# Splitting the value projection into per-tile halves across two slots, on the tensor and scalar engines

A Trainium2 kernel in raw Bass, reviewed for correctness before it was run.

## The reference

~~~python
import numpy as np
import jax
import jax.numpy as jnp
def _softmax(x, axis=-1):
    return jax.nn.softmax(x, axis=axis)
def _gelu(x):
    return jax.nn.gelu(x, approximate=True)
def _silu(x):
    return jax.nn.silu(x)
def _sigmoid(x):
    return jax.nn.sigmoid(x)
def _layernorm(x, axis=-1, eps=1e-05):
    m = jnp.mean(x, axis=axis, keepdims=True)
    v = jnp.var(x, axis=axis, keepdims=True)
    return (x - m) / jnp.sqrt(v + eps)
def _scatter_add(tgt, idx, src, axis=0):
    return tgt.at[idx].add(src)
def _segment_sum(src, seg, n):
    return jax.ops.segment_sum(src, seg, n)
kernel_name = 'mk_seq_preln_d1_jaxref_r8_dd3721'
def setup_inputs(seed: int=0):
    np.random.seed(seed)
    _w = jnp.asarray
    def _L0_attn_setup():
        import jax, jax.numpy as jnp
        import numpy as np
        B, L, D_IN, D_OUT, H, WIN = (1, 256, 128, 128, 16, 64)
        D_H = D_OUT // H
        key = jax.random.key(seed)
        ks = jax.random.split(key, 5)
        s = 0.02
        return {'x': jax.random.normal(ks[0], (B, L, D_IN), dtype=jnp.float32), 'Wq': jax.random.normal(ks[1], (D_IN, D_OUT), dtype=jnp.float32) * s, 'Wk': jax.random.normal(ks[2], (D_IN, D_OUT), dtype=jnp.float32) * s, 'Wv': jax.random.normal(ks[3], (D_IN, D_OUT), dtype=jnp.float32) * s, 'Wo': jax.random.normal(ks[4], (D_OUT, D_IN), dtype=jnp.float32) * s}
    _L0_attn_in = _L0_attn_setup()
    def _L0_ffn_setup():
        import jax, jax.numpy as jnp
        import numpy as np
        TOP_K = 2
        CAPACITY_FACTOR = 1.0
        key = jax.random.key(seed)
        ks = jax.random.split(key, 4)
        sl, bs, hs, ffn, E = (256, 8, 128, 512, 8)
        x = jax.random.normal(ks[0], (sl, bs, hs), dtype=jnp.float32)
        w_router = jax.random.normal(ks[1], (hs, E), dtype=jnp.float32) * 0.02
        w1 = jax.random.normal(ks[2], (E, hs, ffn), dtype=jnp.float32) * 0.02
        w2 = jax.random.normal(ks[3], (E, ffn, hs), dtype=jnp.float32) * 0.02
        bias = jnp.zeros((1, 1, hs), dtype=jnp.float32)
        return {'x': x, 'w_router': w_router, 'w1': w1, 'w2': w2, 'bias': bias}
    _L0_ffn_in = _L0_ffn_setup()
    _d = {'L0_attn_x': _L0_attn_in['x'], 'L0_attn_Wq': _L0_attn_in['Wq'], 'L0_attn_Wk': _L0_attn_in['Wk'], 'L0_attn_Wv': _L0_attn_in['Wv'], 'L0_attn_Wo': _L0_attn_in['Wo'], 'L0_ffn_w_router': _L0_ffn_in['w_router'], 'L0_ffn_w1': _L0_ffn_in['w1'], 'L0_ffn_w2': _L0_ffn_in['w2'], 'L0_ffn_bias': _L0_ffn_in['bias']}
    _x0 = _d['L0_attn_x']
    _d['L0_attn_x'] = jax.random.normal(jax.random.fold_in(jax.random.key(seed), 1), (8, 1024, 128), dtype=_x0.dtype)
    del _x0
    return _d
def reference(L0_attn_x, L0_attn_Wq, L0_attn_Wk, L0_attn_Wv, L0_attn_Wo, L0_ffn_w_router, L0_ffn_w1, L0_ffn_w2, L0_ffn_bias):
    def _L0_attn_ref(x, Wq, Wk, Wv, Wo):
        import jax, jax.numpy as jnp
        import numpy as np
        B, L, D_IN, D_OUT, H, WIN = (1, 256, 128, 128, 16, 64)
        D_H = D_OUT // H
        Bx, Lx, _ = x.shape
        W = min(WIN, Lx)
        scale = D_H ** (-0.5)
        def split_heads(t):
            return t.reshape(Bx, Lx, H, D_H).transpose(0, 2, 1, 3)
        q = split_heads(x @ Wq)
        k = split_heads(x @ Wk)
        v = split_heads(x @ Wv)
        offsets = jnp.arange(W) - (W - 1)
        idx = jnp.arange(Lx)[:, None] + offsets[None, :]
        invalid = idx < 0
        idx = jnp.clip(idx, 0, Lx - 1)
        k_win = jnp.take(k, idx, axis=2)
        v_win = jnp.take(v, idx, axis=2)
        scores = jnp.einsum('bhld,bhlwd->bhlw', q, k_win) * scale
        scores = jnp.where(invalid[None, None, :, :], -jnp.inf, scores)
        attn = jax.nn.softmax(scores, axis=-1)
        ctx = jnp.einsum('bhlw,bhlwd->bhld', attn, v_win)
        ctx = ctx.transpose(0, 2, 1, 3).reshape(Bx, Lx, D_OUT)
        return ctx @ Wo
    def _L0_ffn_ref(x, w_router, w1, w2, bias):
        import jax, jax.numpy as jnp
        import numpy as np
        TOP_K = 2
        CAPACITY_FACTOR = 1.0
        sl, bs, hs = x.shape
        E = w_router.shape[1]
        xf = x.reshape(-1, hs)
        T = xf.shape[0]
        capacity = int(CAPACITY_FACTOR * TOP_K * T / E)
        scores = jax.nn.softmax(xf @ w_router, axis=-1)
        expert_weights, top_experts = jax.lax.top_k(scores, TOP_K)
        flat_e = top_experts.reshape(-1)
        flat_w = expert_weights.reshape(-1)
        N = flat_e.shape[0]
        order = jnp.argsort(flat_e, stable=True)
        bin_ids = flat_e[order]
        tpe = jnp.zeros((E,), jnp.int32).at[flat_e].add(1)
        starts = jnp.cumsum(tpe) - tpe
        offsets = jnp.arange(N) - starts[bin_ids]
        valid = offsets < capacity
        slot = jnp.where(valid, bin_ids * capacity + offsets, E * capacity)
        src = order // TOP_K
        xb = jnp.zeros((E * capacity + 1, hs), x.dtype).at[slot].set(xf[src])
        xb = xb[:-1].reshape(E, capacity, hs)
        h = jax.nn.gelu(jnp.einsum('ech,ehf->ecf', xb, w1))
        y = jnp.einsum('ecf,efh->ech', h, w2).reshape(E * capacity, hs)
        yv = jnp.where(valid[:, None], y[jnp.minimum(slot, E * capacity - 1)], 0.0)
        out = jnp.zeros((T, hs), x.dtype).at[src].add(flat_w[order][:, None] * yv)
        return out.reshape(sl, bs, hs) + bias
    x = L0_attn_x
    x = x + _L0_attn_ref(_layernorm(x, axis=-1), L0_attn_Wq, L0_attn_Wk, L0_attn_Wv, L0_attn_Wo)
    x = x + _L0_ffn_ref(_layernorm(x, axis=-1), L0_ffn_w_router, L0_ffn_w1, L0_ffn_w2, L0_ffn_bias)
    return x
_drawn_inputs = setup_inputs
def setup_inputs(seed=0):
    import zlib
    import numpy as np
    out = dict(_drawn_inputs(seed))
    spreads = {'L0_ffn_bias': (0.0, 0.1)}
    factors = {'L0_attn_Wq': 8.0,
     'L0_attn_Wk': 8.0,
     'L0_attn_Wv': 8.0,
     'L0_attn_Wo': 7.971,
     'L0_ffn_w_router': 5.303,
     'L0_ffn_w1': 4.756,
     'L0_ffn_w2': 4.689}
    for name, (base, spread) in spreads.items():
        noise = np.random.default_rng([zlib.crc32(name.encode()), seed]).standard_normal(out[name].shape)
        drawn = base * np.exp(spread * noise) if base else spread * noise
        out[name] = jnp.asarray(drawn.astype(out[name].dtype))
    for name, factor in factors.items():
        out[name] = (out[name] * factor).astype(out[name].dtype)
    return out
~~~

## The kernel before

This version passed the check below.

Parts that the change does not touch are left out, as marked.

~~~python
import concourse.bass as bass
from concourse import mybir
from contextlib import ExitStack
F32 = mybir.dt.float32
F32R = mybir.dt.float32r
BF16 = mybir.dt.bfloat16
I32 = mybir.dt.int32
U32 = mybir.dt.uint32
ALU = mybir.AluOpType
ACT = mybir.ActivationFunctionType
AX = mybir.AxisListType
BATCH, SEQ, D = 8, 1024, 128
H, DH, WIN = 16, 8, 64
E, TOPK, F = 8, 2, 512
T = BATCH * SEQ
CAP = TOPK * T // E
P = 128
NTILE = T // P
TILES = SEQ // P
PAIRS = TILES // 2
NPAIR = NTILE // 2
BLK = WIN
HP = H // 2
QUADS = 4
HQ = H // QUADS
HALF = P // 2
UNIT = 2 * 512
STRIP = 32
ROW = D + E + 1
SPP = CAP // P
NEG = -1.0e30
EPS = 1e-5
MAGIC = float(0x5F3759DF)
LOWEST = -104.0
FC = F // P
START = 2
CHUNKS = SPP // 4
ADDED = 16 * 4 * CHUNKS // 2
LN_STEPS = 15
ROUTE_STEPS = 2 + 10 + 3 + 6
COUNTS_READ = 2 + 10 + 3 + 2
MASKS = 19
LATE = 25
def moe_block_kernel(nc, x, wq, wk, wv, wo, w_router, w1, w2, bias, out):
    ctx = ExitStack()
    with ctx:
        def sb(name, shape, dt=F32):
            return ctx.enter_context(nc.sbuf_tensor(name, shape, dt))
        def ps(name, shape):
            return ctx.enter_context(nc.psum_tensor(name, shape, F32))
        def sem(name):
            return ctx.enter_context(nc.semaphore(name))
        slots_dram = nc.dram_tensor("slots_dram", (E * CAP, ROW), F32, kind="Internal").ap()
# ... lines 54 to 117 left out
        with nc.sbuf_tensor("empty_rows", [P, SPP, ROW], F32) as empty_rows:
# ... lines 119 to 129 left out
        ATT, LOGITS, COUNTS, MAXIMA = 128, 256, 256, 384
# ... lines 131 to 207 left out
        def _(sp):
# ... lines 209 to 216 left out
            for two in range(2):
                for j in range(HP):
                    at = two * HP + 4 * (j // 2 % 2) + 2 * (j // 4) + j % 2
                    sp.dma_start(wo_sb[at * DH:(at + 1) * DH, :], wo4[two, j]).then_inc(ld_w, 16)
            sp.dma_start(bias_sb[:, :], bias.rearrange("a b d -> (a b) d").to_broadcast([P, D])).then_inc(ld_w, 16)
            sp.dma_start(x_sb[:, 16:NTILE, :], xr[:, 16:NTILE, :]).then_inc(ld_x[1], 16)
# ... lines 223 to 273 left out
        def _(pool):
            pool.memset(ident[:, :], 0.0).then_inc(c_pool, 1)
            pool.memset(headmask[:, :], float(DH) ** -0.5).then_inc(c_pool, 1)
            pool.memset(window[:, :, :], 0.0).then_inc(c_pool, 1)
            pool.memset(before[:, :], 1.0).then_inc(c_pool, 1)
# ... lines 279 to 281 left out
            pool.affine_select(out=headmask[:, :], in_=headmask[:, :], compare_op=ALU.is_ge, fill=0.0, base=0,
                               pattern=[[-DH, H]], channel_multiplier=1).then_inc(c_pool, 1)
            pool.wait_ge(c_pool, 6)
            pool.affine_select(out=headmask[:, :], in_=headmask[:, :], compare_op=ALU.is_ge, fill=0.0,
                               base=DH - 1, pattern=[[DH, H]], channel_multiplier=-1).then_inc(c_pool, 1)
            for half in range(2):
                rows = slice(half * BLK, half * BLK + BLK)
                pool.wait_ge(c_pool, 7 + 6 * half)
                for w in range(3):
                    if w == 0:
                        pool.memset(window[rows, w, 0:BLK], NEG).then_inc(c_pool, 1)
                    else:
                        pool.affine_select(out=window[rows, w, 0:BLK], in_=window[rows, w, 0:BLK],
# ... lines 295 to 299 left out
            pool.wait_ge(c_pool, MASKS)
            pool.memset(v_sb[:, :, :, :, 2 * DH:], 1.0).then_inc(c_ones, 1)
            def late_constants():
                pool.affine_select(out=before[:, :], in_=before[:, :], compare_op=ALU.is_gt, fill=0.0, base=0,
# ... lines 304 to 312 left out
                pool.iota(empty_rows[:, :, ROW - 1].bitcast(I32), pattern=[[1, SPP]], base=T,
                          channel_multiplier=SPP).then_inc(c_pool, 1)
            def send_tile(rows, j, k, slots=slot_id):
                pool.indirect_dma_start(
                    out=slots_dram,
                    out_offset=bass.IndirectOffsetOnAxis(ap=slots[:, k, j:j + 1].bitcast(U32), axis=0),
                    in_=rows[:, j, :],
                    in_offset=None, bounds_check=E * CAP - 1, oob_is_err=False).then_inc(s_scat, 16)
            def send(rows, slots):
                for j in range(TILES):
                    for k in range(2):
                        send_tile(rows, j, k, slots)
            def leave(n, early=False):
                pool.wait_ge(s_x2, 2 * n + 2)
# ... lines 327 to 335 left out
            def sends(b, t, half):
                if (t, half) == ((4, 0) if b < BATCH - 1 else (3, 0)):
                    pool.wait_ge(s_send, START + 16 * (b - 1))
                    pool.sem_inc(s_turn_pool, 1)
                for n, turn in enumerate(this + following if b < BATCH - 1 else at_last):
                    if turn == (t, half) and t >= 3:
                        send_tile(send_rows, n // 2, n % 2)
# ... lines 343 to 349 left out
            def slot(b, t, first=False, second=False):
                for half in range(2):
                    pool.wait_ge(s_scoresT, 2 * (b * TILES + t) + half + 1)
                    if t % 2 == 1 and half == 1 and not (first and t == 1):
                        leave(b * PAIRS + (t - 3) // 2, early=first and t < 5)
                    if not (first or second):
                        sends(b, t, half)
                    if (t, half) == (1, 1) and b > 2:
# ... lines 358 to 401 left out
        def _(act):
            def normed(n):
                b, p = n // PAIRS, n % PAIRS
                if n == 0:
                    act.wait_ge(s_ln_first, 1)
                else:
                    act.wait_ge(s_ln, 1 if b == 0 else max(b, 2))
                if n >= 2:
                    act.wait_ge(s_xnT, n - 1)
                for s in range(2):
                    last = nc.scalar.activation(xn[:, p % 2, s, :], x_sb[:, 2 * n + s, :], ACT.Identity,
                                                bias=ln1[:, b % 2, 0, 2 * p + s:2 * p + s + 1],
                                                scale=ln1[:, b % 2, 1, 2 * p + s:2 * p + s + 1])
                last.then_inc(s_xn, 1)
            def normed_again(b, h):
                act.wait_ge(s_ln, b + 2)
                act.wait_ge(s_send, START + 16 * (b - 1))
                for t in range(4 * h, 4 * h + 4):
                    last = nc.scalar.activation(rows_sb[:, t, 0:D], x_sb[:, (b - 1) * TILES + t, :], ACT.Identity,
                                                bias=ln2[:, t:t + 1], scale=rs_y[:, t:t + 1])
                last.then_inc(s_xn2, 1)
            def normed_T(n, p, bank=proj_ps):
                act.wait_ge(s_xnT, n + 1)
                nc.scalar.copy(xnT[:, BLK + p * 2 * P:BLK + (p + 1) * 2 * P], bank[:, 0:2 * P]).then_inc(s_xnT_sb, 1)
            def queries(n, p, bank=proj_ps):
                act.wait_ge(s_qk, n + 1)
                if n >= 2:
                    act.wait_ge(s_fill, 4 * n - 4)
                for h in range(HQ):
                    nc.scalar.activation(qbd[:, p % 2, :, :, h, :].rearrange("p s b q -> p (s b) q"),
                                         bank[:, 0:2 * P].rearrange("p (c q) -> p c q", q=BLK), ACT.Copy,
                                         scale=quadmask[:, h:h + 1])
            def keys(n, p, bank=proj_ps):
                for gp in range(2):
                    last = nc.scalar.activation(kT[:, gp, BLK + p * 2 * P:BLK + (p + 1) * 2 * P],
                                                bank[:, 2 * P:4 * P], ACT.Copy, scale=evenodd[:, gp:gp + 1])
                last.then_inc(s_k_sb, 1)
            def values(n, p, bank=proj_ps):
                act.wait_ge(s_v, n + 1)
                def put(out_rows, rows, ring, first, count, tile):
                    out_v = v_sb[out_rows, ring, first:first + 2 * count - 1:2, :, 0:2 * DH]
                    in_v = bank[rows, tile * P:(tile + count) * P].rearrange("p (t j c) -> p t j c", t=count, c=2 * DH)
                    return nc.scalar.activation(out_v, in_v, ACT.Copy)
                low, high = slice(0, BLK), slice(BLK, P)
                put(slice(0, P), slice(0, P), p, 1, 2, 0)
                put(high, low, p, 0, 2, 0)
                put(low, high, p, 2, 1, 0)
                put(low, high, (p + 1) % PAIRS, 0, 1, 1).then_inc(s_v_sb, 1)
            def exps(g, gp):
                act.wait_ge(s_scoresT, 2 * g + gp + 1)
                nc.scalar.activation(probsT[:, gp].rearrange("p b k h q -> p (b k h q)"),
                                     sT_ps[:, gp].rearrange("p b c -> p (b c)"), ACT.Exp).then_inc(s_exp, 1)
            def weighted_out(g):
                act.wait_ge(s_pv, 2 * g + 2)
                nc.scalar.copy(u_sb[:, :, :].rearrange("p i q -> p (i q)"), u_ps[:, :]).then_inc(s_u, 1)
            def context_T(g):
                act.wait_ge(s_ctxT, g + 1)
                nc.scalar.copy(ctxT[:, :], tail_ps[:, 0:P]).then_inc(s_ctxT_sb, 1)
            def normed_again_T(b, h):
                act.wait_ge(s_xn2T, 2 * (b - 1) + h + 1)
                nc.scalar.copy(xn2T[:, h, :], o_ps[:, :]).then_inc(s_xn2T_sb, 1)
            def normed_last():
                act.wait_ge(s_ln, BATCH + 2)
                act.wait_ge(s_send, START + 16 * (BATCH - 1))
                for t in range(6):
                    last = nc.scalar.activation(rows_sb[:, t, 0:D], x_sb[:, (BATCH - 1) * TILES + t, :], ACT.Identity,
                                                bias=ln2[:, t:t + 1], scale=rs_y[:, t:t + 1])
                    if t in (3, 5):
                        last.then_inc(s_xn2, 1)
            def normed_last_T(part, tiles, bank):
                act.wait_ge(s_xn2T, 2 * (BATCH - 1) + part + 1)
                cols = slice(tiles[0] % 4 * P, (tiles[-1] % 4 + 1) * P)
                nc.scalar.copy(xn2T[:, tiles[0] // 4, cols], bank[:, cols]).then_inc(s_xn2T_sb, 1)
            def gate_exps(g):
                act.wait_ge(s_shift, g + 1)
                nc.scalar.activation(r_ex[:, :, :], r_sh[:, :, :], ACT.Exp).then_inc(s_rexp, 1)
            def slot(b, t, first=False, last=False):
                g = b * TILES + t
                if t == 5 and not first:
                    normed_again_T(b, 0)
                exps(g, 0)
                if t == 7 and not first:
                    gate_exps(b - 1)
                if not (first and t == 0):
                    weighted_out(g - 1)
                if t % 2 == 0 and (t < 4 or not last):
                    normed_T(b * PAIRS + (t + 4) // 2, (t + 4) // 2 % PAIRS)
                if t % 2 == 1 and (t < 5 or not last):
                    queries(b * PAIRS + (t + 3) // 2, (t + 3) // 2 % PAIRS)
                if t == 4 and not first:
                    normed_again(b, 0)
                if t == 5 and not first:
                    normed_again_T(b, 1)
                exps(g, 1)
                if t % 2 == 1 and (t < 5 or not last):
                    keys(b * PAIRS + (t + 3) // 2, (t + 3) // 2 % PAIRS)
                if t == 4 and not first:
                    normed_again(b, 1)
                if t % 2 == 1 and (t < 7 or not last):
                    values(b * PAIRS + (t + 1) // 2, (t + 1) // 2 % PAIRS)
                if t == 0 or t in (4, 6) and not last:
                    normed(b * PAIRS + (t + 6) // 2)
                if t == 3 and not last:
                    normed(b * PAIRS + 4)
                if not (first and t == 0):
                    context_T(g - 1)
            normed(0)
            normed_T(0, 0)
            act.wait_ge(c_dve, 1)
            queries(0, 0)
            keys(0, 0)
            act.wait_ge(c_dve, 2)
            act.wait_ge(c_ones, 1)
            values(0, 0, o_ps)
            normed(1)
            normed_T(1, 1, u_ps)
            queries(1, 1, u_ps)
            keys(1, 1, u_ps)
            normed(2)
            for t in range(TILES):
                slot(0, t, first=True)
            for b in range(1, BATCH - 1):
                for t in range(TILES):
                    slot(b, t)
            for t in range(TILES):
                slot(BATCH - 1, t, last=True)
            weighted_out(NTILE - 1)
            context_T(NTILE - 1)
            normed_last()
            normed_last_T(0, range(0, 4), proj_ps)
            normed_last_T(1, range(4, 6), o_ps)
            normed_last_T(2, range(6, 8), u_ps)
            gate_exps(BATCH - 1)
            def slots_hi(q, c):
                act.wait_ge(f_xT, q + 1)
                nc.scalar.activation(xT_hl[:, c % 2, 0, :], slotsT_ps, ACT.Copy).then_inc(f_xT_hi, 1)
            def experts(ee, last=False):
                for c in range(2 * CHUNKS):
                    q = ee * 2 * CHUNKS + c
                    for f in range(FC):
                        act.wait_ge(f_h, q * FC + f + 1)
                        nc.scalar.activation(hT[:, c % 2, f, :], hidden_ps[f], ACT.Gelu_apprx_tanh).then_inc(f_gelu, 1)
                    if not (last and c == 2 * CHUNKS - 1):
                        slots_hi(q + 1, c + 1)
            slots_hi(0, 0)
            with act.Fori(0, E // 2 - 1) as ee:
                experts(ee)
            experts(E // 2 - 1, last=True)
        @block.vector
        def _(dve):
            class Chain:
# ... lines 553 to 557 left out
                def wait(self):
                    dve.wait_ge(self.done, self.base + self.steps)
            def tile_stats(at, tile):
                return nc.vector.bn_stats(stats[:, at, :], x_sb[:, bass.ds(tile, 1), :].rearrange("p o d -> p (o d)"))
            def norms(chain, lo, hi, steps):
                m, v, y, a, d = mean[:, lo:hi], veps[:, lo:hi], rs_y[:, lo:hi], rs_a[:, lo:hi], diff[:, lo:hi]
                for step in steps:
# ... lines 565 to 585 left out
                    elif step % 3 == 1:
                        chain.mark(nc.vector.tensor_tensor(out=a, in0=a, in1=v, op=ALU.mult))
                    else:
                        chain.mark(nc.vector.scalar_tensor_tensor(out=y, in0=a, scalar=1.5, in1=y,
                                                                  op0=ALU.add, op1=ALU.mult))
            def keep_norms(chain, lo, seq):
                chain.wait()
                nc.vector.scalar_tensor_tensor(out=ln1[:, seq % 2, 0, :], in0=mean[:, lo:lo + TILES], scalar=-1.0,
                                               in1=rs_y[:, lo:lo + TILES], op0=ALU.mult, op1=ALU.mult)
                return nc.vector.tensor_copy(ln1[:, seq % 2, 1, :], rs_y[:, lo:lo + TILES])
            def part_max(u):
                dve.wait_ge(s_fill, u + 1)
# ... lines 598 to 613 left out
            def normalise(g):
                dve.wait_ge(s_uT, g + 1)
                o = o_ps[:, :].rearrange("p (j c) -> p j c", c=STRIP)
                nc.vector.reciprocal(rden[:, :], o[:, :, 2 * DH]).then_inc(d_rden, 1)
                dve.wait_ge(d_rden, g + 1)
                for par in range(2):
                    q = slice(par * BLK, (par + 1) * BLK)
                    last = nc.vector.tensor_tensor(out=ctx_sb[q, :, par, :].rearrange("p b (j d) -> p b j d", d=DH),
                                                   in0=o[q, :, par * DH:(par + 1) * DH].rearrange("p (b j) d -> p b j d", b=2),
                                                   in1=rden[q, :].rearrange("p (b j) -> p b j", b=2).unsqueeze(3).to_broadcast([BLK, 2, HP, DH]),
                                                   op=ALU.mult)
                last.then_inc(s_ctx, 1)
# ... lines 626 to 633 left out
            def pick(chain, k, part):
# ... lines 635 to 642 left out
                elif part == "equal":
                    if k == 0:
                        chain.mark(nc.vector.tensor_scalar(r_t[:, :, :], r_sh[:, :, :], 0.0, None, ALU.is_equal))
                    else:
                        chain.mark(nc.vector.tensor_tensor(out=r_t[:, :, :], in0=r_pos[:, :, :], in1=over_e,
                                                           op=ALU.is_equal))
# ... lines 649 to 766 left out
            def gap(b, t, half, chain, first):
                g = b * TILES + t
                if half == 0 and not (first and t < 3) or g == NTILE - 1:
                    at = g - 3 + half
                    dve.wait_ge(s_x2, at + 1)
                    done = tile_stats(at % TILES, at)
                    if t == 2 or half == 1:
# ... lines 774 to 786 left out
            def small(b, t, half, chain, route, old_route, first=False, last=False):
# ... lines 788 to 792 left out
                if (t, half) in steps:
# ... lines 794 to 796 left out
                    if steps[t, half][1] == LN_STEPS:
                        if first:
                            done = keep_norms(chain, 0, 1)
                        if ahead:
                            dve.wait_ge(s_xn, b * PAIRS + PAIRS)
                            done = keep_norms(chain, TILES, b)
                        if not first:
# ... lines 804 to 839 left out
            def slot(b, t, chain, route, old_route, first=False, last=False):
                g = b * TILES + t
                ahead = t + 1 < TILES or not last
                part_max(2 * g + 1)
                gap(b, t, 0, chain, first)
# ... lines 845 to 855 left out
                shifts(2 * g + 1)
                if ahead:
                    part_max(2 * g + 2)
                gap(b, t, 1, chain, first)
                small(b, t, 1, chain, route, old_route, first, last)
                if not (first and t == 0):
                    normalise(g - 1)
                if ahead:
                    shifts(2 * g + 2)
            def sequence(b, old_route, first=False, last=False):
# ... lines 866 to 869 left out
                assert chain.steps == LN_STEPS + (b == BATCH - 1)
                assert old_route is None or old_route.steps == ROUTE_STEPS
                return None if first else route
            old_route = None
            for b in range(BATCH):
# ... lines 875 to 925 left out
            def gated(ee, q, c):
                r = c // CHUNKS
                dve.wait_ge(f_y, q + 1)
                if c < 2:
                    dve.wait_ge(f_added, START + 2 * ee)
                else:
                    dve.wait_ge(f_add[c % 2], 16 * 4 * (ee * CHUNKS + c // 2))
                gate = xg[:, r, (c % CHUNKS) * 4:(c % CHUNKS) * 4 + 4, bass.ds(D + 2 * ee + r, 1)]
# ... lines 934 to 943 left out
                    if c == 7 and not last:
                        split_weights(2 * ee + 2, 0)
                    if c > 0:
                        gated(ee, q - 1, c - 1)
                    elif not first:
                        gated(ee - 1, q - 1, 2 * CHUNKS - 1)
                if last:
                    gated(ee, ee * 2 * CHUNKS + 2 * CHUNKS - 1, 2 * CHUNKS - 1)
            split_weights(0, 0)
            slots_lo(0, 0)
            experts(0, first=True)
            with dve.Fori(1, E // 2 - 1) as ee:
                experts(ee)
            experts(E // 2 - 1, last=True)
        @block.tensor
        def _(pe):
            mm = nc.tensor.matmul
            def normed_T(n, p, bank=proj_ps):
                pe.wait_ge(s_xn, n + 1)
                for s in range(2):
                    last = nc.tensor.transpose(bank[:, s * P:(s + 1) * P], xn[:, p % 2, s, :], ident[:, :])
                last.then_inc(s_xnT, 1)
            def query_key(n, p, bank=proj_ps):
                pe.wait_ge(s_xnT_sb, n + 1)
                pair = xnT[:, BLK + p * 2 * P:BLK + (p + 1) * 2 * P]
                mm(bank[:, 0:2 * P], wq_sb[:, :], pair, start=True, stop=True)
                mm(bank[:, 2 * P:4 * P], wk_sb[:, :], pair, start=True, stop=True).then_inc(s_qk, 1)
            def values(n, p, bank=proj_ps):
                for s in range(2):
                    at = BLK + (2 * p + s) * P
                    last = mm(bank[:, s * P:(s + 1) * P], xnT[:, at:at + P], wv_sb[:, :], start=True, stop=True)
                last.then_inc(s_v, 1)
            def fill(t, gp):
                for b in range(2):
                    half = slice(b * HALF, (b + 1) * HALF)
                    if t == 0:
                        for blk in range(2):
                            mm(sT_ps[:, gp, b, blk * 2 * P:(blk + 1) * 2 * P], window[half, blk, :],
                               onehot[half, :].unsqueeze(1).to_broadcast([HALF, HQ, BLK]),
                               start=(blk == 0), stop=True, skip_group_check=(blk > 0))
                    else:
                        mm(sT_ps[:, gp, b, :], window[half, 1, :],
                           onehot[half, :].unsqueeze(1).to_broadcast([HALF, 2 * HQ, BLK]), start=True, stop=True)
                for blk in range(2):
                    at = (2 * t + blk) * BLK
                    for b in range(2):
                        rows = slice(b * HALF, (b + 1) * HALF)
                        last = mm(sT_ps[:, gp, b, blk * 2 * P:(blk + 1) * 2 * P], kT[rows, gp, at:at + P],
                                  qbd[rows, t // 2 % 2, t % 2, blk, :, :].rearrange("p h q -> p (h q)"),
                                  start=False, stop=True, skip_group_check=True)
                last.then_inc(s_fill, 1)
            def maxima_T(u):
                pe.wait_ge(s_kmax, u + 1)
                for i in range(4):
                    last = mm(maxima_ps[u % 2][STRIP * i:STRIP * (i + 1), MAXIMA:MAXIMA + P], kmax[:, u % 2, :], ident[:, :],
                              start=True, stop=True)
                last.then_inc(s_maxT, 1)
            def shifted(u):
                pe.wait_ge(s_moving, u + 1)
                for b in range(2):
                    rows = slice(b * HALF, (b + 1) * HALF)
                    last = mm(sT_ps[:, u % 2, b, :], ones[rows, :], moving[rows, u % 2, :, :].rearrange("p c q -> p (c q)"),
                              start=False, stop=True, skip_group_check=True)
                last.then_inc(s_scoresT, 1)
            def weighted(t, gp):
                for blk in range(2):
                    for c in range(4):
                        b, p2 = c // 2, c % 2
                        last = mm(u_ps[STRIP * c:STRIP * (c + 1), (2 * blk + gp) * P:(2 * blk + gp + 1) * P],
                                  v_sb[:, t // 2, 2 * (t % 2) + blk, 4 * b + 2 * gp + p2, :],
                                  probsT[:, gp, b, blk, 2 * p2:2 * p2 + 2, :].rearrange("p h q -> p (h q)"),
                                  start=True, stop=True)
                last.then_inc(s_pv, 1)
            def weighted_T(g):
                pe.wait_ge(s_u, g + 1)
                for i in range(4):
                    last = nc.tensor.transpose(o_ps[:, i * P:(i + 1) * P], u_sb[:, i, :], ident[:, :])
                last.then_inc(s_uT, 1)
            def context_T(g):
                pe.wait_ge(s_ctx, g + 1)
                for blk in range(2):
                    last = mm(tail_ps[:, blk * BLK:(blk + 1) * BLK], ctx_sb[:, blk, :, :].rearrange("p h c -> p (h c)"),
                              fold[:, :], start=True, stop=True)
                last.then_inc(s_ctxT, 1)
            def project(g):
                last = mm(tail_ps[:, ATT:ATT + D], ctxT[:, :], wo_sb[:, :], start=True, stop=True)
                last.then_inc(s_att, 1)
            def normed_again_T(b, h):
                pe.wait_ge(s_xn2, 2 * (b - 1) + h + 1)
                for i in range(4):
                    last = nc.tensor.transpose(o_ps[:, i * P:(i + 1) * P], rows_sb[:, 4 * h + i, 0:D],
                                               ident[:, :])
                last.then_inc(s_xn2T, 1)
            def normed_last_T(part, tiles, bank):
                if part < 2:
                    pe.wait_ge(s_xn2, 2 * (BATCH - 1) + part + 1)
                else:
                    pe.wait_ge(s_xn2_last, 1)
                for i in tiles:
                    last = nc.tensor.transpose(bank[:, i % 4 * P:(i % 4 + 1) * P], rows_sb[:, i, 0:D], ident[:, :])
                last.then_inc(s_xn2T, 1)
            def router_last(part, tiles):
                pe.wait_ge(s_xn2T_sb, 2 * (BATCH - 1) + part + 1)
                for i in tiles:
                    last = mm(tail_ps[:, LOGITS + i * E:LOGITS + (i + 1) * E], xn2T[:, i // 4, (i % 4) * P:(i % 4 + 1) * P],
                              wr_sb[:, :], start=True, stop=True)
                return last
            def router(b, tiles):
                pe.wait_ge(s_xn2T_sb, 2 * (b - 1) + 1 + max(tiles) // 4)
                for i in tiles:
                    last = mm(tail_ps[:, LOGITS + i * E:LOGITS + (i + 1) * E], xn2T[:, i // 4, (i % 4) * P:(i % 4 + 1) * P],
                              wr_sb[:, :], start=True, stop=True)
                return last
            def counts(g, bank=tail_ps):
                pe.wait_ge(s_sel, g + 1)
                sel = r_sel[:, :, :].rearrange("p t e -> p (t e)")
                W = (TILES + 1) * E
                mm(bank[:, COUNTS:COUNTS + W], before[:, :], sel, start=True, stop=False)
                for back in range(1, TILES + 1):
                    last = mm(bank[:, COUNTS + back * E:COUNTS + W], ones[:, :], sel[:, 0:W - back * E],
                              start=False, stop=(back == TILES))
                return last
            def slot(b, t, first=False, last=False):
                g = b * TILES + t
                ahead = t + 1 < TILES or not last
                done, left = not (first and t == 0), not (first and t < 2)
                shifted(2 * g)
                if done:
                    pe.wait_ge(s_exp, 2 * g)
                    weighted((t - 1) % TILES, 1)
                if left:
                    pe.wait_ge(s_ctxT_sb, g - 1)
                    if t == 6 and not first:
                        router(b, range(4, 8)).then_inc(s_lg, 1)
                    if t == 1 and b > 1:
                        counts(b - 2).then_inc(s_pos, 1)
                    project(g - 2)
                if t == 5 and not first:
                    pe.wait_ge(s_xn2T_sb, 2 * (b - 1) + 1)
                maxima_T(2 * g + 1)
                if t % 2 == 1 and (t < 5 or not last):
                    query_key(b * PAIRS + (t + 3) // 2, (t + 3) // 2 % PAIRS)
                if t % 2 == 0 and (t < 4 or not last):
                    n = b * PAIRS + (t + 4) // 2
                    pe.wait_ge(s_v_sb, n - 1)
                    pe.wait_ge(s_k_sb, n)
                    normed_T(n, (t + 4) // 2 % PAIRS)
                pe.wait_ge(s_exp, 2 * g + 1)
                if ahead:
                    if t % 2 == 1:
                        pe.wait_ge(s_k_sb, b * PAIRS + (t + 1) // 2 + 1)
                    fill((t + 1) % TILES, 0)
                if t == 5 and not first:
                    pe.wait_ge(s_negmax, 2 * g + 2)
                    normed_again_T(b, 1)
                shifted(2 * g + 1)
                if t % 2 == 0:
                    pe.wait_ge(s_v_sb, b * PAIRS + t // 2 + 1)
                if done:
                    pe.wait_ge(s_u, g)
                weighted(t, 0)
                if done:
                    if left:
                        pe.wait_ge(s_ctx, g - 1)
                    if t == 5 and not first:
                        pe.wait_ge(s_xn2T_sb, 2 * b)
                    weighted_T(g - 1)
                if not ahead:
                    counts(b - 1, proj_ps).then_inc(s_pos, 1)
                if ahead:
                    maxima_T(2 * g + 2)
                if t % 2 == 1 and (t < 7 or not last):
                    n = b * PAIRS + (t + 1) // 2
                    if t < 5 or not last:
                        pe.wait_ge(s_k_sb, n + 2)
                    values(n, (t + 1) // 2 % PAIRS)
                if ahead:
                    pe.wait_ge(s_exp, 2 * g + 2)
                    fill((t + 1) % TILES, 1)
                if done:
                    if ahead:
                        pe.wait_ge(s_negmax, 2 * g + 3)
                    pe.wait_ge(s_ctx, g)
                    if t == 5 and not first:
                        router(b, range(0, 4))
                    context_T(g - 1)
                if t == 4 and not first:
                    normed_again_T(b, 0)
            def fill_zeros(n):
                for i in range(n):
                    mm(u_ps[:, :], zeros[:, 0:P], zeros[:, :], start=True, stop=True)
            pe.wait_ge(c_zeros, 1)
            fill_zeros(18)
            pe.wait_ge(c_pool, 5)
            normed_T(0, 0)
            fill_zeros(2)
            pe.wait_ge(ld_qkv, 16 * 3)
            query_key(0, 0)
            values(0, 0, o_ps)
            fill_zeros(5)
            pe.wait_ge(c_dve, 1)
            pe.wait_ge(c_pool, MASKS)
            pe.wait_ge(s_k_sb, 1)
            fill(0, 0)
            fill(0, 1)
            normed_T(1, 1, u_ps)
            maxima_T(0)
            query_key(1, 1, u_ps)
            pe.wait_ge(ld_w, 16 * 18)
            for t in range(TILES):
                slot(0, t, first=True)
            pe.wait_ge(c_pool, LATE)
            for b in range(1, BATCH):
                for t in range(TILES):
                    slot(b, t, last=(b == BATCH - 1))
            pe.wait_ge(s_exp, 2 * NTILE)
            weighted(TILES - 1, 1)
            pe.wait_ge(s_ctxT_sb, NTILE - 1)
            project(NTILE - 2)
            pe.wait_ge(s_ctx, NTILE - 1)
            weighted_T(NTILE - 1)
            pe.wait_ge(s_x2, NTILE - 1)
            context_T(NTILE - 1)
            pe.wait_ge(s_ctxT_sb, NTILE)
            project(NTILE - 1)
            pe.wait_ge(d_route, ROUTE_STEPS * (BATCH - 2) + COUNTS_READ)
            normed_last_T(0, range(0, 4), proj_ps)
            normed_last_T(1, range(4, 6), o_ps)
            pe.wait_ge(s_x2, NTILE)
            router_last(0, range(0, 4))
# ... lines 1174 to 1178 left out
            PARTS = ((0, 0), (0, 1), (1, 0))
# ... lines 1180 to 1185 left out
            def hidden(ee, c, first):
# ... lines 1187 to 1190 left out
                for f in range(FC):
                    if not (first and c == 0):
                        pe.wait_ge(f_gelu, (q - 1) * FC + f + 1)
                    for i, (a, b) in enumerate(PARTS):
                        last = mm(hidden_ps[f], w1_hl[:, r, a, f * P:(f + 1) * P], xT_hl[:, c % 2, b, :],
                                  start=(i == 0), stop=(i == 2))
                    last.then_inc(f_h, 1)
            def results(q, c):
# ... lines 1199 to 1201 left out
                for k in range(4):
                    for f in range(FC):
                        last = mm(y_ps[c % 2][:, k * D:(k + 1) * D], hT[:, c % 2, f, k * P:(k + 1) * P],
                                  w2_sb[:, r, f, :], start=(f == 0), stop=(f == FC - 1))
                last.then_inc(f_y, 1)
# ... lines 1207 to 1220 left out
            pe.wait_ge(s_u, NTILE)
            pe.wait_ge(s_exp, 2 * NTILE)
            pe.wait_ge(s_xn2T_sb, 2 * (BATCH - 1) + 3)
            slots_T(0, 0)
# ... lines 1225 to 1228 left out
_INS = ["L0_attn_x", "L0_attn_Wq", "L0_attn_Wk", "L0_attn_Wv", "L0_attn_Wo", "L0_ffn_w_router",
        "L0_ffn_w1", "L0_ffn_w2", "L0_ffn_bias"]
def kernel(**inputs):
# ... lines 1232 to 1237 left out
    for name in _INS:
        a = _np.ascontiguousarray(inputs[name])
        arrays[f"in_{name}"] = a
        args.append(nc.dram_tensor(f"in_{name}", a.shape, _mybir.dt.from_np(a.dtype), kind="ExternalInput").ap())
    out = nc.dram_tensor("out_0", (T + CAP, D), _mybir.dt.float32, kind="ExternalOutput").ap()
    moe_block_kernel(nc, *args, out)
    r = _run(nc, [arrays], core_ids=[0])
    return r.results[0]["out_0"][0:T].reshape(BATCH, SEQ, D)
~~~

## The change

The value projection of a pair of tiles used to be produced and evacuated in one piece at the end of an odd slot. The change produces tile 0 there and tile 1 early in the following even slot, so each slot carries a shorter burst on the tensor and scalar engines. `s_v` and `s_v_sb` now count tiles instead of pairs. `fill` moves ahead of the transposes and the value matmuls, so the score path waits less.

~~~diff
--- before.py
+++ after.py
@@ -435,19 +435,18 @@
                 for gp in range(2):
                     last = nc.scalar.activation(kT[:, gp, BLK + p * 2 * P:BLK + (p + 1) * 2 * P],
                                                 bank[:, 2 * P:4 * P], ACT.Copy, scale=evenodd[:, gp:gp + 1])
                 last.then_inc(s_k_sb, 1)
-            def values(n, p, bank=proj_ps):
-                act.wait_ge(s_v, n + 1)
-                def put(out_rows, rows, ring, first, count, tile):
-                    out_v = v_sb[out_rows, ring, first:first + 2 * count - 1:2, :, 0:2 * DH]
-                    in_v = bank[rows, tile * P:(tile + count) * P].rearrange("p (t j c) -> p t j c", t=count, c=2 * DH)
-                    return nc.scalar.activation(out_v, in_v, ACT.Copy)
+            def values(n, p, tile, bank=proj_ps):
+                act.wait_ge(s_v, 2 * n + tile + 1)
                 low, high = slice(0, BLK), slice(BLK, P)
-                put(slice(0, P), slice(0, P), p, 1, 2, 0)
-                put(high, low, p, 0, 2, 0)
-                put(low, high, p, 2, 1, 0)
-                put(low, high, (p + 1) % PAIRS, 0, 1, 1).then_inc(s_v_sb, 1)
+                ring, after = (p, 2) if tile == 0 else ((p + 1) % PAIRS, 0)
+                for out_rows, rows, at, place in ((slice(0, P), slice(0, P), p, 2 * tile + 1), (high, low, p, 2 * tile),
+                                                  (low, high, ring, after)):
+                    last = nc.scalar.activation(v_sb[out_rows, at, place, :, 0:2 * DH],
+                                                bank[rows, tile * P:(tile + 1) * P].rearrange("p (j c) -> p j c", c=2 * DH),
+                                                ACT.Copy)
+                last.then_inc(s_v_sb, 1)
             def exps(g, gp):
                 act.wait_ge(s_scoresT, 2 * g + gp + 1)
                 nc.scalar.activation(probsT[:, gp].rearrange("p b k h q -> p (b k h q)"),
                                      sT_ps[:, gp].rearrange("p b c -> p (b c)"), ACT.Exp).then_inc(s_exp, 1)
@@ -483,8 +482,10 @@
                 if t == 7 and not first:
                     gate_exps(b - 1)
                 if not (first and t == 0):
                     weighted_out(g - 1)
+                if t % 2 == 0 and not (first and t == 0):
+                    values(b * PAIRS + t // 2, t // 2 % PAIRS, 1)
                 if t % 2 == 0 and (t < 4 or not last):
                     normed_T(b * PAIRS + (t + 4) // 2, (t + 4) // 2 % PAIRS)
                 if t % 2 == 1 and (t < 5 or not last):
                     queries(b * PAIRS + (t + 3) // 2, (t + 3) // 2 % PAIRS)
@@ -497,9 +498,9 @@
                     keys(b * PAIRS + (t + 3) // 2, (t + 3) // 2 % PAIRS)
                 if t == 4 and not first:
                     normed_again(b, 1)
                 if t % 2 == 1 and (t < 7 or not last):
-                    values(b * PAIRS + (t + 1) // 2, (t + 1) // 2 % PAIRS)
+                    values(b * PAIRS + (t + 1) // 2, (t + 1) // 2 % PAIRS, 0)
                 if t == 0 or t in (4, 6) and not last:
                     normed(b * PAIRS + (t + 6) // 2)
                 if t == 3 and not last:
                     normed(b * PAIRS + 4)
@@ -511,9 +512,10 @@
             queries(0, 0)
             keys(0, 0)
             act.wait_ge(c_dve, 2)
             act.wait_ge(c_ones, 1)
-            values(0, 0, o_ps)
+            values(0, 0, 0, o_ps)
+            values(0, 0, 1, o_ps)
             normed(1)
             normed_T(1, 1, u_ps)
             queries(1, 1, u_ps)
             keys(1, 1, u_ps)
@@ -967,13 +969,12 @@
                 pe.wait_ge(s_xnT_sb, n + 1)
                 pair = xnT[:, BLK + p * 2 * P:BLK + (p + 1) * 2 * P]
                 mm(bank[:, 0:2 * P], wq_sb[:, :], pair, start=True, stop=True)
                 mm(bank[:, 2 * P:4 * P], wk_sb[:, :], pair, start=True, stop=True).then_inc(s_qk, 1)
-            def values(n, p, bank=proj_ps):
-                for s in range(2):
+            def values(n, p, tiles, bank=proj_ps):
+                for s in tiles:
                     at = BLK + (2 * p + s) * P
-                    last = mm(bank[:, s * P:(s + 1) * P], xnT[:, at:at + P], wv_sb[:, :], start=True, stop=True)
-                last.then_inc(s_v, 1)
+                    mm(bank[:, s * P:(s + 1) * P], xnT[:, at:at + P], wv_sb[:, :], start=True, stop=True).then_inc(s_v, 1)
             def fill(t, gp):
                 for b in range(2):
                     half = slice(b * HALF, (b + 1) * HALF)
                     if t == 0:
@@ -1082,24 +1083,27 @@
                     pe.wait_ge(s_xn2T_sb, 2 * (b - 1) + 1)
                 maxima_T(2 * g + 1)
                 if t % 2 == 1 and (t < 5 or not last):
                     query_key(b * PAIRS + (t + 3) // 2, (t + 3) // 2 % PAIRS)
-                if t % 2 == 0 and (t < 4 or not last):
-                    n = b * PAIRS + (t + 4) // 2
-                    pe.wait_ge(s_v_sb, n - 1)
-                    pe.wait_ge(s_k_sb, n)
-                    normed_T(n, (t + 4) // 2 % PAIRS)
+                if t % 2 == 0 and not (first and t == 0):
+                    n = b * PAIRS + t // 2
+                    pe.wait_ge(s_v_sb, 2 * n + 1)
+                    values(n, t // 2 % PAIRS, (1,))
                 pe.wait_ge(s_exp, 2 * g + 1)
                 if ahead:
                     if t % 2 == 1:
                         pe.wait_ge(s_k_sb, b * PAIRS + (t + 1) // 2 + 1)
                     fill((t + 1) % TILES, 0)
+                if t % 2 == 0 and (t < 4 or not last):
+                    n = b * PAIRS + (t + 4) // 2
+                    pe.wait_ge(s_v_sb, 2 * (n - 1))
+                    pe.wait_ge(s_k_sb, n)
+                    normed_T(n, (t + 4) // 2 % PAIRS)
                 if t == 5 and not first:
                     pe.wait_ge(s_negmax, 2 * g + 2)
                     normed_again_T(b, 1)
                 shifted(2 * g + 1)
-                if t % 2 == 0:
-                    pe.wait_ge(s_v_sb, b * PAIRS + t // 2 + 1)
+                pe.wait_ge(s_v_sb, 2 * (b * PAIRS + t // 2) + t % 2 + 1)
                 if done:
                     pe.wait_ge(s_u, g)
                 weighted(t, 0)
                 if done:
@@ -1111,16 +1115,16 @@
                 if not ahead:
                     counts(b - 1, proj_ps).then_inc(s_pos, 1)
                 if ahead:
                     maxima_T(2 * g + 2)
+                if ahead:
+                    pe.wait_ge(s_exp, 2 * g + 2)
+                    fill((t + 1) % TILES, 1)
                 if t % 2 == 1 and (t < 7 or not last):
                     n = b * PAIRS + (t + 1) // 2
                     if t < 5 or not last:
                         pe.wait_ge(s_k_sb, n + 2)
-                    values(n, (t + 1) // 2 % PAIRS)
-                if ahead:
-                    pe.wait_ge(s_exp, 2 * g + 2)
-                    fill((t + 1) % TILES, 1)
+                    values(n, (t + 1) // 2 % PAIRS, (0,))
                 if done:
                     if ahead:
                         pe.wait_ge(s_negmax, 2 * g + 3)
                     pe.wait_ge(s_ctx, g)
@@ -1138,9 +1142,9 @@
             normed_T(0, 0)
             fill_zeros(2)
             pe.wait_ge(ld_qkv, 16 * 3)
             query_key(0, 0)
-            values(0, 0, o_ps)
+            values(0, 0, (0, 1), o_ps)
             fill_zeros(5)
             pe.wait_ge(c_dve, 1)
             pe.wait_ge(c_pool, MASKS)
             pe.wait_ge(s_k_sb, 1)
~~~

## The check

The check is the build for the chip, then a run in the instruction-level simulator with its race detector on. The run must end, and the outputs must be finite and agree with the reference within bounds. The ways it can end:

A. it passes
B. a data race: two accesses to the same memory (SBUF, PSUM or DRAM) that nothing orders, a PSUM bank conflict among them
C. a semaphore race: a wait that different increments can meet, or an increment or clear that is not ordered with a wait and can change what the wait sees
D. deadlock or hang: instructions wait on each other for ever, whether the build finds the cycle, the simulator stops, or the run times out
E. NaN or inf turns up in an output or on the way
F. wrong values: finite, but they differ from the reference by more than the check allows
G. a read of memory that was never written or still holds another tile's data, or an access out of bounds
H. the build refuses the kernel: no space, an operand or instruction that the hardware rules do not allow, or a check of the builder such as low-precision accumulation
I. the chip stops the program with an error

## The review, before the run

**Counts.** PE `values` raises `s_v` once per tile. The prologue reaches 2, slot (0,1) reaches 3 and slot (0,2) reaches 4, so tile `tile` of pair n is increment 2n+tile+1. ACT waits for exactly that with `act.wait_ge(s_v, 2 * n + tile + 1)`, and `s_v_sb` follows the same formula. At t=7 tile 0 belongs to pair 4(b+1), and slot (b+1,0) takes its tile 1. The guard `not (first and t == 0)` matches on both engines. The last sequence ends at 64 on both semaphores.

**Layout in `v_sb`.** Tile 0 writes place 1 whole, place 0 high and place 2 low. Tile 1 writes place 3 whole, place 2 high and place 0 low of the next ring entry. These are the old four puts, and the shapes agree as [rows, 8, 16]. Safe.

**`v_sb` readers.** Even t needs `s_v_sb` ≥ 2n+1 and odd t needs 2n+2. The wait `2 * (b * PAIRS + t // 2) + t % 2 + 1` gives both. Place 0 low comes from the previous pair's tile 1, which has a smaller count. Overwrites come a ring later and are ordered through `s_v`. Safe.

**`proj_ps` in the loop.**
- Tile 0 is written after `pe.wait_ge(s_k_sb, n + 2)`, so queries and keys have left the bank.
- Tile 1 is written after `pe.wait_ge(s_v_sb, 2 * n + 1)`, so ACT has finished reading tile 0 in that bank.
- `normed_T` waits for `2 * (n - 1)`, which means both tiles of the pair in the bank are out.
- `query_key` waits for `s_xnT_sb`.
- In the last sequence, values(31) at t=5 has no key wait, but `s_v_sb` ≥ 62 precedes it. `counts(b - 1, proj_ps)` follows `s_v_sb` ≥ 64. Safe.

**Deadlock.** In an even slot ACT runs exps(g,0), weighted_out, values tile 1, normed_T, exps(g,1). PE emits shifted(2g), weighted, values tile 1, fill, normed_T, shifted(2g+1). Each wait points to earlier work on the other engine. In an odd slot, `fill((t + 1) % TILES, 1)` needs exps(g,1), and tile 0 then needs keys(n+1). ACT issues both before its own values. No cycle.

**Moved fills.** The `s_exp`, `s_k_sb` and qbd dependencies still precede them. `qbd` reuse through `s_fill` is unchanged. `weighted(0, 0)` into `u_ps` still follows the `s_k_sb` ≥ 2 wait before `normed_T`.

**Prologue, least trusted.** PE runs `values(0, 0, (0, 1), o_ps)`. It issues two matmuls back to back, into `o_ps[:, 0:128]` and then `o_ps[:, 128:256]`, each with its own increment. ACT runs `values(0, 0, 0, o_ps)`, which waits only for `s_v` ≥ 1 and reads `o_ps[:, 0:128]`.

That wait covers the first matmul only. The second matmul writes the same 2 KiB bank on the same partitions, and no semaphore orders it before the three ACT reads. The earlier waits on `c_dve` and `c_ones` guard constants and appear unrelated to PE, though their producers are partly left out. `s_qk` was raised before either value matmul.

Previously one increment after both matmuls closed this. The loop closes it with the `2 * n + 1` wait, but the prologue has no counterpart.

The Trainium skill's page "PSUM — Partial Sum Buffer" says a TensorE write and a ScalarE access to one bank and quadrant collide even at disjoint columns. In likely timing, four query and two key activations precede the read, so the matmul has probably finished. A detector that judges only time overlap or bytes would therefore stay silent. One that judges ordering per bank reports it.

**Numerics.** The arithmetic is unchanged, so finite and correct values are expected if the run completes.

Chances: A 36%, B 55%, C 2%, D 3%, E 0.5%, F 1.5%, G 1%, H 0.5%, I 0.5%.

Forecast: B

## The result

The version failed with a data race.

~~~text
PsumBankConflict: PSUM bank conflict (core 0): Activation READ(o_ps) and the earlier PE WRITE(o_ps) both use PSUM bank 5, partitions 0-31, and nothing orders them: the earlier instruction is PE instruction #26 and engine Activation is only synchronized with PE instructions through #25. Two engines may not access one 2048-byte PSUM bank within the same 32-partition quadrant at the same time, reads included and whether or not their bytes overlap (here partitions 0-127 on PE and 0-127 on Activation): the bank is one single-ported RAM per partition and the hardware does not arbitrate. On trn2 the NEFF runs to completion and NRT reports TRAINIUM_NC_ERROR_TYPE_PSUM_COLLISION (NRT_EXEC_COMPLETED_WITH_ERR, code 1004), a colliding read can return corrupted data and a colliding Activation or DVE write is mostly dropped; measured for every pairing of a PE write, an Activation read or write and a DVE read or write in one block, clean across quadrants and across banks. Order the two with a semaphore wait, or put them on different banks. (neuron-cc's scheduler fences such pairs, in a pass concourse does not run; Tile serializes the accesses to each PSUM bank.)
Prior Instruction I-5885 :  PE Matmult out=[dt.float32@o_ps_set+128:[[512, 128], [1, 128]]] in=[dt.float32@wv_sb_set:[[128, 128], [1, 128]], dt.float32@xnT_set+192:[[1088, 128], [1, 128]]] start_tensor_calc=True stop_tensor_calc=True tile_size=(128, 128) tile_position=(0, 0)  update:S[s_v]++1
Current Instruction I-1142 : ACT Activation wait:S[s_v]>=1 out=[dt.float32@v_sb_set+256:[[4096, 128], [32, 8], [1, 16]]] in=[dt.float32@o_ps_set:[[512, 128], [1, 128]], 0, 1, 0] func=ActivationFunctionType.Copy 
~~~

## The repair

A later version passed the same check. Against the failing version:

~~~diff
--- before.py
+++ after.py
@@ -507,18 +507,19 @@
                 if not (first and t == 0):
                     context_T(g - 1)
             normed(0)
             normed_T(0, 0)
             act.wait_ge(c_dve, 1)
             queries(0, 0)
             keys(0, 0)
             act.wait_ge(c_dve, 2)
             act.wait_ge(c_ones, 1)
+            act.wait_ge(s_v, 2)
             values(0, 0, 0, o_ps)
             values(0, 0, 1, o_ps)
             normed(1)
             normed_T(1, 1, u_ps)
             queries(1, 1, u_ps)
             keys(1, 1, u_ps)
             normed(2)
             for t in range(TILES):
                 slot(0, t, first=True)
~~~

## Why

**The fault.** It lies in the prologue, where both value tiles share `o_ps`. PE runs `values(0, 0, (0, 1), o_ps)`. After the change, each tile's matmul carries its own `.then_inc(s_v, 1)`. ACT runs `values(0, 0, 0, o_ps)`, whose wait `act.wait_ge(s_v, 2 * n + tile + 1)` is `s_v >= 1` for n = 0, tile = 0. Of PE's two value matmuls, that value covers tile 0's alone.

**Counting PE instructions.** Taking matmuls and transposes in code order:

- `fill_zeros(18)` is #1 to #18.
- `normed_T(0, 0)` is two transposes, #19 and #20.
- `fill_zeros(2)` is #21 and #22.
- `query_key(0, 0)` is #23 and #24.
- `values(0, 0, (0, 1), o_ps)` is #25 for tile 0 and #26 for tile 1.

This agrees with the message: ACT is "only synchronized with PE instructions through #25", and the unordered write is #26. The printed operands agree as well. The PE output is at `o_ps_set+128`, and its input is `xnT_set+192`, which is `BLK + P` = 64 + 128 for s = 1. The ACT instruction has `wait:S[s_v]>=1` and reads `o_ps_set` from column 0. It writes `v_sb_set+256`, which is place 1 of ring 0, so it is the first copy of tile 0.

**Why disjoint columns do not help.** ACT reads columns 0-127 and PE writes columns 128-255. A PSUM bank is 512 fp32 columns wide, so both lie in one bank and cover the same partitions. The message states the rule as one bank and one 32-partition quadrant, "whether or not their bytes overlap".

**Why the version before was ordered.** Its PE `values` raised `s_v` once, on `last`, after both matmuls. One increment meant both tiles were done. The change made the same value 1 mean tile 0 only. In the loop, PE holds tile 1 back with `pe.wait_ge(s_v_sb, 2 * n + 1)` until ACT has read tile 0 out of the bank. The prologue issues both tiles back to back and has no such wait.

**The repair.** The one added line, `act.wait_ge(s_v, 2)`, stands before `values(0, 0, 0, o_ps)`. The value 2 is reached only when #26 has completed, so every ACT read of `o_ps` there follows both writes. This is a cure: it adds the missing order and restores the coverage of the old single increment. The two `s_v` waits inside the prologue's `values` calls are then already met.

It makes no new cycle. Before those two matmuls PE waits on `c_zeros`, `c_pool`, `ld_qkv`, and on `s_xn` and `s_xnT_sb`. ACT supplies the last two in `normed(0)` and `normed_T(0, 0)`, ahead of the new wait. The later version passed the check.

**Lines with nothing to do with it.** The repair leaves alone the loop's split of the tiles, the moved `fill` and `normed_T`, the rewritten `v_sb` copies and the new `s_v_sb` counts. With all of them unchanged the later version passes, so none of them needed mending for this check.

**Not settled.** Another cure would have PE wait for `s_v_sb >= 1` between the two prologue matmuls, as the loop does; not run. Whether the two accesses ever overlap in time is not shown either.

## On a chip

The hazard is real on a chip: the Trainium skill's "PSUM — Partial Sum Buffer" reports that a TensorE write and a ScalarE access to one bank and quadrant, even at disjoint columns, raise a collision (status 1004) and that colliding reads mostly return wrong data. That needs overlap in time; by the code, ACT runs four query and two key activations after `s_qk` before this read, while PE goes straight on to the two value matmuls, so an overlap here may be rare. No chip run is shown.

## The review in hindsight

The review forecast B and named the right place, the prologue's two matmuls into `o_ps` against an ACT wait of `s_v >= 1`. The deciding step was "That wait covers the first matmul only", followed by the remark that the loop's `2 * n + 1` wait "has no counterpart" in the prologue. It then applied the bank rule instead of comparing columns.

Its doubt about `c_dve` and `c_ones` is settled by the message: ACT was ordered with PE only through #25. The 36% left on A rested on the thought that a detector might judge by time overlap or by bytes, and the tool judged by ordering per bank and quadrant. Its clearing of the loop is supported by the later version, which passes with the loop unchanged.

## What to carry to other kernels

When one semaphore increment for a group of writes is split into one per write, check every caller again, prologue included, because an old value now promises less. Ask whether the writes share a PSUM bank and a 32-partition quadrant: if they do, a reader of the first write on another engine must be ordered with the later ones too, even at disjoint columns. If the steady loop holds the second write back with a wait, look for the same wait, or a wait for the full count, wherever the loop is peeled.
